# A change to a kernel

A Trainium2 kernel in raw Bass. Each change is traced through the code before it is run; then its result is given, and at the end why.

## The inputs

From the reference program:

~~~python
kernel_name = 'mk_cond_resid_d4_seqx_r2_c32cd9'
~~~

The reference program's inputs, by name, type and shape:

~~~text
x: float32 [2, 2048, 512]
cond_512: float32 [2, 256]
itok_BxS_0_999: int32 [2, 2048]
itok_BxS_0_4: int32 [2, 2048]
cond_64: float32 [2, 64]
fside_Bx32_0: float32 [2, 32]
mask_BxS_ik0: int32 [2, 2048]
L0_cond_k_aff_w: float32 [512, 256]
L0_cond_k_aff_b: float32 [512]
L0_cond_k_w: float32 [512, 512]
L0_cond_k_b: float32 [512]
L0_cond_o_aff_w: float32 [512, 256]
L0_cond_o_aff_b: float32 [512]
L0_cond_o_w: float32 [512, 512]
L0_cond_o_b: float32 [512]
L1_cond_W_dec: float32 [256, 15390]
L1_cond_b_dec: float32 [15390]
L1_cond_V: float32 [30, 512]
L2_cond_weight: float32 [512, 512]
L2_cond_bias: float32 [512]
L2_cond_affine_w: float32 [512, 256]
L2_cond_affine_b: float32 [512]
L3_cond_pw_g: float32 [500, 512]
L3_cond_pw_b: float32 [500, 512]
L3_cond_cp_g: float32 [5, 512]
L3_cond_cp_b: float32 [5, 512]
L3_cond_tm_g: float32 [5, 512]
L3_cond_tm_b: float32 [5, 512]
L3_cond_ms_g: float32 [3, 512]
L3_cond_ms_b: float32 [3, 512]
L3_cond_mem_W1: float32 [256, 512]
L3_cond_mem_b1: float32 [512]
L3_cond_mem_W2: float32 [512, 512]
L3_cond_mem_b2: float32 [512]
L3_cond_mem_g: float32 [512]
L3_cond_mem_be: float32 [512]
L3_cond_noi_W1: float32 [64, 512]
L3_cond_noi_b1: float32 [512]
L3_cond_noi_W2: float32 [512, 512]
L3_cond_noi_b2: float32 [512]
L3_cond_noi_g: float32 [512]
L3_cond_noi_be: float32 [512]
L3_cond_res_W1: float32 [32, 512]
L3_cond_res_b1: float32 [512]
L3_cond_res_W2: float32 [512, 512]
L3_cond_res_b2: float32 [512]
L3_cond_res_g: float32 [512]
L3_cond_res_be: float32 [512]
L3_cond_int_W1: float32 [3072, 512]
L3_cond_int_b1: float32 [512]
L3_cond_int_W2: float32 [512, 512]
L3_cond_int_b2: float32 [512]
L3_cond_int_g: float32 [512]
L3_cond_int_be: float32 [512]
L3_cond_aw: float32 [6]
~~~

## The kernel

This version passes the check below. Parts that the changes do not touch are left out, as marked.

~~~python
import numpy as np
import concourse.bass as bass
from concourse import mybir
from contextlib import ExitStack
F32 = mybir.dt.float32
F32R = mybir.dt.float32r
I32 = mybir.dt.int32
ALU = mybir.AluOpType
ACT = mybir.ActivationFunctionType
AX = mybir.AxisListType.X
B, N, F = 2, 2048, 512
P = 128
T = B * N // P
TB = N // P
C = F // P
H = 16
D = F // H
Q = P // D
PR = D // 2
S = 256
BIG = 2.0 ** 98
DEMOD_K, STYLE_O = range(2)
G = 4
WIDE = G * P
GROUPS = T // G
TABLE_BATCH, TABLE_COMP, TABLE_SCALE = 0, B, B + 5
TABLE = B + 5 + 3
LOW = 32
RANK = 30
MLPS = ("mem", "noi", "res")
MLP_ROWS = 3 * LOW
BLOCKS = ("h", "t", "m", "n", "r", "s")
def allocator(nc, ctx, sems):
    def sb(name, shape, dt=F32):
        return ctx.enter_context(nc.sbuf_tensor(name, shape, dt))
    def ps(name, shape):
        return ctx.enter_context(nc.psum_tensor(name, shape, F32))
    def sem(name):
        sems.append(nc.alloc_semaphore(name=name))
        return sems[-1]
    return sb, ps, sem
def staged(nc, stage, *args):
    sems = []
    stage(nc, sems, *args)
    nc.clear_and_free_semaphores(sems)
    nc.all_engine_barrier()
SOFTMAX = ("mx", "low", "e", "total", "rinv", "a", "at")
NORM = ("stats", "mean", "var", "rstd", "shift")
KEYS = ("scaled", "biased", "turned")
MIX = ("back", "styled", "turned")
def nth(links, link, k):
    return len(links) * (k - 1) + links.index(link) + 1
def later(t, n):
    return t >= n
def row(vector, partitions):
    return vector.rearrange("(a f) -> a f", a=1).to_broadcast((partitions, vector.shape[0]))
def styles_turned(nc, out, aff, cond):
    for i in range(C):
        for c in range(S // P):
            mm = nc.tensor.matmul(out[:, i, :], aff[:, c, i * P:(i + 1) * P], cond[:, c, :], start=c == 0, stop=c == S // P - 1)
    return mm
def square_sums(nc, out, wsq, stsq):
    for o in range(C):
        for c in range(C):
            mm = nc.tensor.matmul(out[:, o, :], wsq[:, c, o * P:(o + 1) * P], stsq[:, c, :], start=c == 0, stop=c == C - 1)
    return mm
def diagonals(nc, diag, ident, column):
    for c in range(C):
        last = nc.vector.tensor_scalar(diag[:, c, :], ident[:, :], column[:, c:c + 1], None, ALU.mult)
    return last
def raw_source(I, item):
    weight = I[item] if isinstance(item, str) else I["int_W1"][item * F:(item + 1) * F, :]
    return weight.rearrange("(c p) f -> p c f", p=P)
def flat(tile):
    return tile[:, :, :].rearrange("p c f -> p (c f)")
def order(engine):
# ... lines 77 to 109 left out
    for s in range(1, T + 2):
        yield "refine", s
def run_order(engine, attend, prepare, split, refine, lift=None, low_rank=None, chunk=None, begin=None, first_end=None):
    for kind, s in order(engine):
        if kind == "attend":
            attend(s, lambda o, s=s: 0 <= s - o < T)
            prepare(s)
        elif kind == "split":
            split(s)
        elif kind == "refine":
            refine(s, lambda o, s=s: 0 <= s - o < T)
        elif kind == "lift" and lift:
            lift(s)
        elif kind == "low_rank" and low_rank:
            low_rank(s)
        elif kind == "chunk" and chunk:
            chunk(0, s)
        elif kind == "begin" and begin:
            begin()
        elif kind == "first_end" and first_end:
            first_end(0, s)
SPLITS = ("x", "t", "h", "s", "out")
def body(nc, sems, I, A, M, ident, cond, style_t, demod_t, wv, table_t, u_dram, a_dram, x1_dram, out):
    out_tiles = out.rearrange("(t p) f -> t p f", p=P)
    U_AT, ROUNDS = 5, -(-RANK // Q)
    U_END = U_AT + 2 * (ROUNDS - 1)
    O_AT = 2 * G
    FOLD_AT = T - 3
    SECOND = GROUPS // B
    EARLY = range(4, 8)
    SEED_AT = 8
# ... lines 141 to 154 left out
    scale2, bias2, bias1, codes, ids = (tables[n] for n in ("scale2", "bias2", "bias1", "codes", "ids"))
    half, xt, fh, fl, z, y, x3s, xn, h1, tt, ss, h, g_out, f2, o, path, comp, scal = (
        M[n] for n in ("half", "xt", "fh", "fl", "z", "y", "x3s", "xn", "h1", "tt", "ss", "h", "g_out", "f2", "o", "path", "comp", "scal"))
    out_raw, a_stage, b2, gain, shift, id_rows, one_hot, pid = (
        M[n] for n in ("out_raw", "a_stage", "b2", "gain", "shift", "id_rows", "one_hot", "pid"))
# ... lines 160 to 181 left out
    with ExitStack() as ctx:
# ... lines 183 to 193 left out
        ps_y = ps("ps_y", [P, WIDE])
        tp = [ps(f"tp{i}", [P, C, P]) for i in range(3)]
        ps_3 = ps("ps_3", [P, F])
        ps_4 = ps("ps_4", [P, F])
        ps_z = ps("ps_z", [P, WIDE])
# ... lines 199 to 206 left out
        ps_style_o = (ps_t[:, :, :].rearrange("p c q -> p (c q)"), ps_v[:, :, :, :].rearrange("p a h c -> p (a h c)"))
        x3_turned = tp[0][:, :, :].rearrange("p c q -> p (c q)")
        ps_style = ps_x[:, 0:C * B].rearrange("p (c b) -> p c b", c=C)
        ps_last = ps_x[0:B * LOW, C * B:C * B + B]
# ... lines 211 to 267 left out
        x1_ready = sem("x1_ready")
        x1_stored = [sem(f"x1_stored{i}") for i in range(3)]
        dec_in = [sem(f"dec_in{i}") for i in range(2)]
        dec_used = sem("dec_used")
# ... lines 272 to 309 left out
        z_ready = sem("z_ready")
        v_done = sem("v_done")
        x2_ready = sem("x2_ready")
        l2_done = sem("l2_done")
        y_ready = sem("y_ready")
        yc_ready = sem("yc_ready")
        x3_ready = sem("x3_ready")
        x3s_ready = sem("x3s_ready")
        turned = {n: sem(f"{n}_turned") for n in names}
        hi_ready = {n: sem(f"{n}_hi_ready") for n in names}
        lo_ready = {n: sem(f"{n}_lo_ready") for n in names}
        xn_ready = sem("xn_ready")
        t_ready = sem("t_ready")
        s_ready = sem("s_ready")
        h1_ready = sem("h1_ready")
        h1b_ready = sem("h1b_ready")
        hn_ready = sem("hn_ready")
        h_ready = sem("h_ready")
        hot_ready = sem("hot_ready")
        l3x_done = sem("l3x_done")
        l3t_done = sem("l3t_done")
        l3_done = sem("l3_done")
        g_ready = sem("act_g_ready")
        l4_done = sem("l4_done")
        f2_ready = sem("f2_ready")
        fn_ready = sem("fn_ready")
        fg_ready = sem("fg_ready")
        o_ready = sem("o_ready")
        stored = sem("stored")
        applied = (xn_ready, hn_ready, fn_ready)
        block = ctx.enter_context(nc.Block())
        column_halves = (slice(0, F // 2), slice(F // 2, F))
        chunk_halves = (slice(0, C // 2), slice(C // 2, C))
        last_g = (tp[2], tp[1])
        def has_o(s):
            return 0 <= s - O_AT < T
        def u_round(s):
            r, odd = divmod(s - U_AT, 2)
            return r, not odd and 0 <= r < ROUNDS
        def ranks(r):
            return [(g, Q * r + g) for g in range(Q) if Q * r + g < RANK]
        def dec(r, g):
            return raw[2 * (r % 2) + g // 2][:, 2 * (g % 2):2 * (g % 2) + 2, :]
        def front(s):
            g, k = (s + 5) // G, (s + 5) % G
            return g, k, g < GROUPS
        @block.sync
        def _(sp):
            sp.dma_start(cond[:, :, :], I["cond_t"].rearrange("(c p) b -> p c b", p=P)).then_inc(style_k_in, 16)
            sp.dma_start(affs[0], I["aff_k_t"].rearrange("(c p) f -> p c f", p=P)).then_inc(style_k_in, 16)
            sp.dma_start(aff_kbt[:, :, :], I["aff_bt"]).then_inc(style_k_in, 16)
            sp.dma_start(x_in[0][:, :, :], I["x_turned"][0]).then_inc(x_landed[0], 16)
            sp.dma_start(pick[:, :], I["pick"]).then_inc(consts_in, 16)
            sp.dma_start(ident[:, :], I["ident"]).then_inc(consts_in, 16)
            sp.dma_start(at[0:2, 0:4, :].rearrange("p a b -> p (a b)"), I["mask_l"]).then_inc(consts_in, 16)
            sp.dma_start(e[0:2, :, :].rearrange("p a b -> p (a b)"), I["mask_r"]).then_inc(consts_in, 16)
            sp.dma_start(bias_k[:, :], row(I["k_b"], P)).then_inc(bias_in, 16)
            sp.dma_start(x_in[1][:, :, :], I["x_turned"][1]).then_inc(x_landed[1], 16)
            sp.dma_start(c64_wide[:, :], I["cond64_t"]).then_inc(mlp1_in, 16)
            sp.dma_start(c32_wide[:, :], I["fside_t"]).then_inc(mlp1_in, 16)
            sp.dma_start(mlp_w1[0], I["mem_W1"].rearrange("(c p) f -> p c f", p=P)).then_inc(mlp1_in, 16)
            sp.dma_start(mlp_w1[1], I["noi_W1"]).then_inc(mlp1_in, 16)
            sp.dma_start(mlp_w1[2], I["res_W1"]).then_inc(mlp1_in, 16)
            for i, dst in enumerate((vec_b1, vec_b2, vec_g, vec_be)):
                sp.dma_start(dst[0:MLP_ROWS, :], I["mlp_vectors"][i]).then_inc(vec_in, 16)
            sp.dma_start(aw[:, :], row(I["aw"], P)).then_inc(vec_in, 16)
            sp.dma_start(affs[1], I["aff_o_t"].rearrange("(c p) f -> p c f", p=P)).then_inc(aff_o_in, 16)
            sp.dma_start(aff_ob[:, :], row(I["aff_o_b"], P)).then_inc(vec_in, 16)
            sp.dma_start(bias_o[:, :], I["o_b_t"]).then_inc(bias_in, 16)
            sp.dma_start(mask_rows[:, :], I["mask_rows"]).then_inc(bias_in, 16)
            sp.dma_start(aff[:, :, :], I["aff_2_t"].rearrange("(c p) f -> p c f", p=P)).then_inc(aff_o_in, 16)
            sp.dma_start(aff_bt[:, :], I["aff_2_bt"]).then_inc(aff_o_in, 16)
            def residual(n):
                g, fo = divmod(n, G)
                if later(n, 3):
                    sp.wait_ge(x1_stored[n % 3], 16 * (n // 3))
                else:
                    sp.wait_ge(mlp_step, 6)
                sp.dma_start(xb[n % 3][:, :], I["x_wide"][g, fo]).then_inc(res_landed[n % 3], 16)
            def attend(s, has):
# ... lines 390 to 393 left out
                if has_o(s - 1):
                    n = s - 1 - O_AT
                    g, fo = divmod(n, G)
                    sp.wait_ge(x1_ready, n + 1)
                    sp.dma_start(x1_dram[g, :, fo, :], xb[n % 3][:, :]).then_inc(x1_stored[n % 3], 16)
                if s >= 0 and has(-2):
                    t = s + 2
# ... lines 401 to 421 left out
            def prepare(s):
# ... lines 423 to 476 left out
                if s == T + 4:
                    sp.wait_ge(mix_step, nth(MIX, "turned", T))
                    sp.wait_ge(mix_step, nth(MIX, "styled", T))
                    sp.wait_ge(scores_done, T)
                    sp.dma_start(out_raw[:, :, :], raw_source(I, "int_W2")).then_inc(out_raw_in, 16)
                    sp.wait_ge(mixed, T)
                    sp.dma_start(shift[:, :], row(I["int_be"], P)).then_inc(tables_in, 16)
            def split(n):
                if n == "s":
                    for p in range(3):
                        count = len(range(p, T, 3))
                        if p == (T - 1) % 3:
                            sp.wait_ge(x1_ready, T)
                            sp.dma_start(x1_dram[GROUPS - 1, :, C - 1, :], xb[p][:, :]).then_inc(x1_stored[p], 16)
                    sp.wait_ge(o_done, T)
                    for tile, src in ((b2, "int_b2"), (gain, "int_g")):
                        sp.dma_start(tile[:, :], row(I[src], P)).then_inc(tables_in, 16)
            def load(g):
                if later(g, 2):
                    sp.wait_ge(turned["x3"], G * (g - 1))
                    sp.wait_ge(lo_ready["x3"], G * (g - 1))
                else:
                    sp.wait_ge(mixed, T)
                sp.dma_start(xt[g % 2][:, :, :], x1_dram[g]).then_inc(x1_in[g % 2], 16)
            def refine(s, has):
                g, k, ahead = front(s)
                f = s - 2
                if has(0):
# ... lines 505 to 507 left out
                if k == 3 and g + 1 < GROUPS:
                    if g + 1 == GROUPS - 1:
                        for p in range(3):
                            sp.wait_ge(x1_stored[p], 16 * len(range(p, T, 3)))
                    load(g + 1)
                if has(2) and f < T - 1:
# ... lines 514 to 523 left out
                if k == 0 and g == SECOND:
                    for c in range(2, C):
                        sp.wait_ge(a_lo_ready, C + c - 1)
                        sp.dma_start(a_stage[c % 2][:, :], a_dram[:, c, :]).then_inc(a_back[c % 2], 16)
            run_order("SP", attend, prepare, split, refine)
            sp.wait_ge(stored, 16 * (T + 1))
        def product(out_ps, a, w, first=True, last=True):
            terms = [(x, w_, c) for c in range(C) for x, w_ in ((hi[a], w[0]), (hi[a], w[1]), (lo[a], w[0]))]
            for n, (x, w_, c) in enumerate(terms):
                mm = nc.tensor.matmul(out_ps[:, :], x[:, c, :], w_[:, c, :], start=first and n == 0, stop=last and n == len(terms) - 1)
            return mm
        def product_turned(out_ps, at_, w, x_hi, x_lo):
            terms = [(x, w_, c) for c in range(C) for x, w_ in ((x_hi, w[0]), (x_hi, w[1]), (x_lo, w[0]))]
            for n, (x, w_, c) in enumerate(terms):
                mm = nc.tensor.matmul(out_ps[:, :], w_[:, c, at_], x[:, c], start=n == 0, stop=n == len(terms) - 1)
            return mm
        def turn(src, bank):
            for c in range(C):
                mm = nc.tensor.transpose(bank[:, c, :], src[:, c * P:(c + 1) * P], ident[:, :])
            return mm
        @block.tensor
        def _(pe):
            def keep_busy(bank, count):
                for i in range(count):
                    nc.tensor.matmul(bank[:, 0:2 * P], ones, all_ones, start=True, stop=True)
# ... lines 549 to 552 left out
            def row_sum(wsq_):
                for c in range(C):
                    mm = nc.tensor.matmul(ps_x[LOW * c:LOW * c + LOW, :], sq_wide[:, c, :], wsq_[:, c, :], start=True, stop=True)
                return mm
            def mix(s):
                t, p = s - 3, (s + 1) % 2
# ... lines 559 to 569 left out
            def project_o(s):
                n = s - O_AT
                g, fo = divmod(n, G)
                pe.wait_ge(ol_ready, G * (g + 1))
                if later(n, 1):
                    pe.wait_ge(x1_ready, n)
                else:
                    pe.wait_ge(wsplit_lo[1], C)
                    pe.wait_ge(table_ready, 6)
                product_turned(ps_o, slice(fo * P, (fo + 1) * P), (wo_hi, wo_lo), oh[g % 2], ol[g % 2]).then_inc(o_done, 1)
            def column_sum():
                for c in range(C):
                    mm = nc.tensor.matmul(ps_first[:, c, :], row_sums[:, c * P:(c + 1) * P], pick[:, 0:B], start=True, stop=True)
                return mm
            pairs = ((xh, wk_hi), (xh, wk_lo), (xl, wk_hi))
            terms = [(x, w_, c) for c in range(C) for x, w_ in pairs]
            first_terms = [(x, w_, c) for x, w_ in pairs for c in range(C)]
            def k_products(some, first, last):
                for n, (x, w_, c) in enumerate(some):
                    mm = nc.tensor.matmul(ps_k[:, :], x[:, c, :], w_[:, c, :], start=first and n == 0, stop=last and n == len(some) - 1)
                return mm
            def attend(s, has):
                if has(2):
                    t, p = s - 2, s % 2
                    pe.wait_ge(k_step, nth(KEYS, "turned", t + 1))
                    if later(t, 1):
                        pe.wait_ge(v_ready, t)
# ... lines 597 to 628 left out
                if due:
                    pe.wait_ge(dec_in[r % 2], 16 * sum(len(ranks(i)) for i in range(r % 2, r + 1, 2)))
                    if later(r, 1):
                        pe.wait_ge(u_row_ready, r)
# ... lines 633 to 651 left out
            def table_product(item, n):
                held = raw[{2: 0, 3: 1, 0: 2, 4: 1, 5: 2, 1: 1}[item]]
                for c in range(C):
                    mm = nc.tensor.matmul(ps_tab[LOW * c:LOW * c + TABLE, :], table_t[:, item, c, :], held[:, c, :],
                                          start=n == 0, stop=n == 5)
                mm.then_inc(tab_used, 1)
# ... lines 658 to 670 left out
            def turn_rows(src, out_ps):
                for c in range(C):
                    mm = nc.tensor.transpose(out_ps[:, c, :], src[0:MLP_ROWS, c * P:(c + 1) * P], ident[0:MLP_ROWS, 0:MLP_ROWS])
                return mm
            def prepare(s):
                if s == -1:
# ... lines 677 to 801 left out
                if s == FOLD_AT + C:
# ... lines 803 to 805 left out
                    nc.tensor.matmul(ps_x[0:TABLE, :], fold[:, :], tab_part[:, :], start=True, stop=True).then_inc(fold_step, 1)
            def split(n):
                pass
            def chunk(g, fo):
# ... lines 810 to 833 left out
            def low_rank(g):
                pe.wait_ge(x1_lo_ready, g + 1)
                if later(g, 1):
                    pe.wait_ge(z_ready, g)
                else:
                    pe.wait_ge(a_sum_ready, 2 * C - 1)
                    pe.wait_ge(u_step, 10)
                for n, x in enumerate((fh, fl)):
                    for j in range(C):
                        mm = nc.tensor.matmul(ps_z[:, :], u_parts[:, g // SECOND, j, :], x[:, j, :],
                                              start=n == 0 and j == 0, stop=n == 1 and j == C - 1)
                mm.then_inc(u_done, 1)
            def turn_x3(b):
                q, i = divmod(b, G)
                pe.wait_ge(x3_ready, C * (q + 1))
                if later(b, 2):
                    pe.wait_ge(lo_ready["h"], b - 1)
                else:
                    pe.wait_ge(softmax_step, nth(SOFTMAX, "low", T))
                for j in range(C):
                    mm = nc.tensor.transpose(tp[0][:, j, :], xt[q % 2][:, j, i * P:(i + 1) * P], ident[:, :])
                mm.then_inc(turned["x3"], 1)
            def x_product(c):
                pe.wait_ge(lo_ready["x3"], c + 1)
                if later(c, 1):
                    pe.wait_ge(g_ready, c)
                else:
                    pe.wait_ge(w_lo_ready, 1)
                    pe.wait_ge(ol_ready, T)
                product(ps_3, "x3", Wt["x"], last=False).then_inc(l3x_done, 1)
            def turn_g(d):
                pe.wait_ge(g_ready, d + 1)
                if later(d, 1):
                    pe.wait_ge(lo_ready["g"], d)
                else:
                    pe.wait_ge(mix_step, nth(MIX, "back", T))
                turn(g_out, tp[2]).then_inc(turned["g"], 1)
            def last_out():
                pe.wait_ge(f2_ready, T - 1)
                pe.wait_ge(tables_in, 16 * 3)
                nc.tensor.matmul(ps_4[:, :], ident[:, :], b2[:, :], start=True, stop=False)
                pe.wait_ge(g_ready, T)
                pe.wait_ge(lo_ready["g"], T - 1)
                pe.wait_ge(lo_ready["s"], T)
                for bank, chunks in zip(last_g, chunk_halves):
                    for c in range(chunks.start, chunks.stop):
                        mm = nc.tensor.transpose(bank[:, c, :], g_out[:, c * P:(c + 1) * P], ident[:, :])
                    mm.then_inc(turned["g"], 1)
                for j, chunks in enumerate(chunk_halves):
                    pe.wait_ge(lo_ready["g"], T + j)
                    for c in range(chunks.start, chunks.stop):
                        for x, w in ((hi["g"], Wt["out"][0]), (hi["g"], Wt["out"][1]), (lo["g"], Wt["out"][0])):
                            mm = nc.tensor.matmul(ps_4[:, :], x[:, c, :], w[:, c, :], start=False, stop=c == C - 1 and x is lo["g"])
                mm.then_inc(l4_done, 1)
            def begin():
                turn_x3(0)
            def refine(s, has):
                g, k, ahead = front(s)
                b, c, d = s + 1, s, s - 1
                if s == 0:
                    chunk(g, k - 1)
                if has(-1) and b > 0:
                    turn_x3(b)
                if s == 1:
                    turn_g(0)
                if has(0):
                    pe.wait_ge(t_ready, c + 1)
                    if later(c, 1):
                        pe.wait_ge(lo_ready["s"], c)
                    else:
                        pe.wait_ge(v_ready, T)
                    turn(tt, tp[1]).then_inc(turned["t"], 1)
                if ahead and k >= 1 and s != 1:
                    chunk(g, k if s == 0 else k - 1)
                if d == T - 1:
# ... lines 909 to 914 left out
                if has(0):
# ... lines 916 to 918 left out
                    pe.wait_ge(lo_ready["t"], c + 1)
                    turn(ss, tp[1]).then_inc(turned["s"], 1)
                    pe.wait_ge(h_ready, c + 1)
                    if has(-1):
                        pe.wait_ge(xn_ready, b + 1)
                        pe.wait_ge(x3s_ready, b + 1)
                    turn(h, tp[0]).then_inc(turned["h"], 1)
                    if c == 0:
                        pe.wait_ge(w_lo_ready, 2)
                    product(ps_3, "t", Wt["t"], first=False, last=False).then_inc(l3t_done, 1)
                if ahead and k == 3:
                    chunk(g, 3)
                if has(1) and d < T - 1:
# ... lines 932 to 938 left out
                if has(0):
                    pe.wait_ge(lo_ready["s"], c + 1)
                    if c == 0:
                        pe.wait_ge(w_lo_ready, 3)
                    product(ps_3, "s", Wt["s"], first=False, last=False)
                if ahead and k == 0 and b > 0:
                    low_rank(g)
                if has(0):
                    pe.wait_ge(lo_ready["h"], c + 1)
                    if c == 0:
                        pe.wait_ge(w_lo_ready, 4)
                    product(ps_3, "h", Wt["h"], first=False, last=False)
                    pe.wait_ge(hot_ready, c + 1)
                    if c == 0:
                        pe.wait_ge(fold_step, 3)
                    nc.tensor.matmul(ps_3[:, :], one_hot[:, :], tab[:, :], start=False, stop=True).then_inc(l3_done, 1)
            run_order("PE", attend, prepare, split, refine, None, low_rank, chunk, begin)
        @block.scalar
        def _(act):
            def split_high(j, c):
                nc.scalar.activation((wk_hi, wo_hi)[j][:, c, :], w_raw[j][:, c, :], ACT.Copy).then_inc(wsplit_hi[j], 1)
# ... lines 960 to 964 left out
            def diagonal(dst, src):
                for q in range(Q):
                    g = slice(D * q, D * q + D)
                    last = nc.scalar.activation(dst[g, :, q, :], src[g, :, :], ACT.Copy)
                return last
            def high_o(t):
                g, j = divmod(t, G)
                act.wait_ge(mix_step, nth(MIX, "turned", t + 1))
                if g >= 2:
                    act.wait_ge(o_done, G * (g - 1))
                else:
                    act.wait_ge(wsplit_lo[g], C)
                    act.wait_ge(square_ready[g], C)
                nc.scalar.activation(oh[g % 2][:, :, j, :], ps_t[:, :, :], ACT.Copy).then_inc(oh_ready, 1)
            def attend(s, has):
# ... lines 980 to 996 left out
                if has(1):
                    t, p = s - 1, (s + 1) % 2
                    act.wait_ge(k_step, nth(KEYS, "turned", t + 1))
                    if later(t, 2):
                        act.wait_ge(scores_done, t - 1)
# ... lines 1002 to 1022 left out
            def prepare(s):
# ... lines 1024 to 1041 left out
                if s == 0:
                    for b in range(B):
                        act.wait_ge(wide_mm, b + 1)
                        nc.scalar.activation(bc[:, DEMOD_K, b, :], ps_diag[b], ACT.Copy).then_inc(demod_bc_ready, 1)
                        if b == 0:
                            act.wait_ge(mlp_step, 2)
                            nc.scalar.activation(mlp_h1[0:MLP_ROWS, :], mlp_h1[0:MLP_ROWS, :], ACT.Silu).then_inc(mlp_step, 1)
                    act.wait_ge(aw_step, 2)
                    nc.scalar.activation(aw_exp[:, :], aw_low[:, :], ACT.Exp).then_inc(aw_step, 1)
# ... lines 1051 to 1061 left out
                if s == 28:
                    act.wait_ge(u_step, 1)
                    act.wait_ge(tab_used, 6)
                    nc.scalar.activation(tab_part[:, :], ps_tab[:, :], ACT.Copy).then_inc(part_ready, 1)
            def split(n):
                w = Wt[n][0]
                if n == "x":
                    act.wait_ge(x_sum_ready, 3)
                    act.wait_ge(scores_done, T)
                    act.wait_ge(tab_used, 6)
                    nc.scalar.activation(w[:, :, :], raw[0][:, :, :], ACT.Copy).then_inc(w_hi_ready, 1)
                elif n == "t":
                    act.wait_ge(o_done, G * (GROUPS - 1))
                    act.wait_ge(raw_in[1], 16 * 3)
                    nc.scalar.activation(w[:, :, :], raw[1][:, :, :], ACT.Copy, scale=wv[:, 1:2]).then_inc(w_hi_ready, 1)
                elif n == "s":
                    act.wait_ge(o_done, T)
                    act.wait_ge(raw_in[2], 16 * 2)
                    nc.scalar.activation(w[:, :, :], raw[2][:, :, :], ACT.Copy, scale=wv[:, 5:6]).then_inc(w_hi_ready, 1)
                elif n == "h":
                    act.wait_ge(raw_in[3], 16 * 2)
                    act.wait_ge(w_lo_ready, 2)
                    nc.scalar.activation(w[:, :, :], raw[3][:, :, :], ACT.Copy, scale=wv[:, 0:1]).then_inc(w_hi_ready, 1)
                else:
                    act.wait_ge(out_raw_in, 16)
                    act.wait_ge(w_lo_ready, 3)
                    nc.scalar.activation(w[:, :, :], out_raw[:, :, :], ACT.Copy).then_inc(w_hi_ready, 1)
            def high(n, t, bank, used, count):
                act.wait_ge(turned[n], t + 1)
                if count > 0:
                    act.wait_ge(used, count)
                else:
                    act.wait_ge(o_done, T)
                nc.scalar.activation(hi[n][:, :, :], bank[:, :, :], ACT.Copy).then_inc(hi_ready[n], 1)
            def normalize(k, t, dst, src):
                act.wait_ge(norm_step[k], nth(NORM, "shift", t + 1) + (k == LN3 and t == T - 1))
                nc.scalar.activation(dst, src, ACT.Identity, bias=shift_n[:, k:k + 1], scale=rstd[:, k:k + 1]).then_inc(applied[k], 1)
            def second_high(j):
                act.wait_ge(a_back[j % 2], 16 * (j // 2 + 1))
                nc.scalar.activation(Wt["2"][0][:, j, :], a_stage[j % 2][:, :], ACT.Copy).then_inc(a_hi_ready, 1)
            def layer2_out(g, fo):
                n, b = C * g + fo, g // SECOND
                act.wait_ge(l2_done, n + 1)
                if later(n, 1):
                    act.wait_ge(x3_ready, n)
                else:
                    act.wait_ge(fold_step, 1)
                    act.wait_ge(const_ready, 4)
                nc.scalar.activation(y[:, :], ps_y[:, :], ACT.Identity, bias=bias2[:, fo, b:b + 1],
                                     scale=scale2[:, fo, b:b + 1]).then_inc(y_ready, 1)
            def lift(g):
                act.wait_ge(x1_in[g % 2], 16 * (g // 2 + 1))
                if later(g, 1):
                    act.wait_ge(l2_done, C * g)
                else:
                    act.wait_ge(k_done, T)
                nc.scalar.activation(fh[:, :, :], xt[g % 2][:, :, :], ACT.Copy).then_inc(x1_hi_ready, 1)
                if g == SECOND:
                    second_high(0)
                    second_high(1)
            def low_rank(g):
                act.wait_ge(u_done, g + 1)
                if later(g, 1):
                    act.wait_ge(v_done, C * g)
                else:
                    act.wait_ge(v_split, 2)
                    act.wait_ge(bias_mm, 2)
                nc.scalar.activation(z[:, :], ps_z[:, :], ACT.Copy).then_inc(z_hi_ready, 1)
                if g == SECOND:
                    second_high(2)
                    second_high(3)
            def silu(d):
                act.wait_ge(l3_done, d + 1)
                if later(d, 1):
                    act.wait_ge(turned["g"], d)
                else:
                    act.wait_ge(w_lo_ready, 5)
                nc.scalar.activation(g_out[:, :], ps_3[:, :], ACT.Silu).then_inc(g_ready, 1)
            def x3_high(b):
                q, i = divmod(b, G)
                act.wait_ge(l3x_done, b)
                nc.scalar.activation(hi["x3"][:, :, :], xt[q % 2][:, :, i * P:(i + 1) * P], ACT.Copy).then_inc(hi_ready["x3"], 1)
            def begin():
                act.wait_ge(x3_ready, C)
                act.wait_ge(a_stored[0], 16 * 2)
                act.wait_ge(a_stored[1], 16 * 2)
                nc.scalar.activation(hi["x3"][:, :, :], xt[0][:, :, 0:P], ACT.Copy).then_inc(hi_ready["x3"], 1)
                split("h")
                act.wait_ge(k_done, T)
                normalize(LN1, 0, xn[:, :], x3_turned)
            def refine(s, has):
                g, k, ahead = front(s)
                b, c, d, f = s + 1, s, s - 1, s - 2
                if b == 0:
                    low_rank(g)
                    split("s")
                if has(1) and d > 0:
                    silu(d)
                if s == 0:
                    layer2_out(g, k - 1)
                if has(0):
                    high("t", c, tp[1], l3_done, c)
                if d == T - 1:
                    for j, (bank, chunks) in enumerate(zip(last_g, chunk_halves)):
                        act.wait_ge(turned["g"], T + j)
                        act.wait_ge(l4_done, T - 1)
                        nc.scalar.activation(hi["g"][:, chunks, :], bank[:, chunks, :], ACT.Copy).then_inc(hi_ready["g"], 1)
                if has(2) and f < T - 1:
                    normalize(LN3, f, f2[:, :], f2[:, :])
                if f == T - 1:
                    act.wait_ge(norm_step[LN3], nth(NORM, "shift", T) + 1)
                    act.wait_ge(o_ready, T - 1)
                    for cols in column_halves:
                        nc.scalar.activation(f2[:, cols], ps_4[:, cols], ACT.Identity, bias=shift_n[:, LN3:LN3 + 1],
                                             scale=rstd[:, LN3:LN3 + 1]).then_inc(fn_ready, 1)
                if has(-1) and b > 0:
# ... lines 1178 to 1180 left out
                    normalize(LN1, b, xn[:, :], x3_turned)
                if ahead and k >= 1 and s != 0:
                    layer2_out(g, k - 1)
                if has(1) and d < T - 1:
                    high("g", d, tp[2], l4_done, d)
                if has(0):
                    high("s", c, tp[1], l3_done, c)
                if d == T - 1:
                    act.wait_ge(norm_step[LN3], nth(NORM, "var", T) + 1)
                    act.wait_ge(applied[LN3], T - 1)
                    nc.scalar.activation(rstd[:, LN3:LN3 + 1], inverse[:, :], ACT.Sqrt).then_inc(norm_step[LN3], 1)
                if ahead and k == 0 and g >= 2:
                    lift(g)
                if c == 0:
                    high("h", 0, tp[0], l3t_done, 1)
                    split("out")
                    x3_high(1)
                    nc.scalar.activation(inverse[:, :], half[:, :], ACT.Silu)
                    silu(0)
                if c == 1:
                    high("h", c, tp[0], l3t_done, c + 1)
                if has(-1):
                    act.wait_ge(h1b_ready, b + 1)
                    normalize(LN2, b, h1[:, :], h1[:, :])
                if ahead and k == 3:
                    layer2_out(g, 3)
                if has(0) and c > 1:
                    high("h", c, tp[0], l3t_done, c + 1)
                if has(-1) and b > 1:
                    x3_high(b)
                if ahead and k == 0 and b > 0:
                    low_rank(g)
            run_order("ACT", attend, prepare, split, refine, lift, low_rank, layer2_out, begin)
        @block.vector
        def _(dve):
# ... lines 1216 to 1224 left out
            def style_of(j, sums, step):
                dve.wait_ge(style_step, step)
                nc.vector.tensor_tensor(style_t[:, j, :, :], sums, aff_kbt[:, j, :].unsqueeze(2).to_broadcast((P, C, B)),
                                        ALU.add).then_inc(style_step, 1)
                dve.wait_ge(style_step, step + 1)
                nc.vector.tensor_tensor(sq_wide[:, :, 0:B], style_t[:, j, :, :], style_t[:, j, :, :], ALU.mult).then_inc(style_step, 1)
            def split_low(j, c):
                dve.wait_ge(wsplit_hi[j], c + 1)
                nc.vector.tensor_tensor((wk_lo, wo_lo)[j][:, c, :], w_raw[j][:, c, :], (wk_hi, wo_hi)[j][:, c, :].bitcast(F32),
                                        ALU.subtract).then_inc(wsplit_lo[j], 1)
# ... lines 1235 to 1241 left out
            def low_o(t):
                g, j = divmod(t, G)
                dve.wait_ge(oh_ready, t + 1)
                nc.vector.tensor_tensor(ol[g % 2][:, :, j, :], ps_t[:, :, :], oh[g % 2][:, :, j, :].bitcast(F32), ALU.subtract).then_inc(ol_ready, 1)
            def x1_end(s):
                n = s - O_AT
                g, fo = divmod(n, G)
                b = g * G // TB
                dve.wait_ge(o_done, n + 1)
                dve.wait_ge(xb_ready, n + 1)
                if n == 0:
                    dve.wait_ge(demod_ready, 3)
                nc.vector.scalar_tensor_tensor(xb[n % 3][:, :], ps_o[:, :], demod_t[:, 1, fo, b:b + 1], xb[n % 3][:, :],
                                               ALU.mult, ALU.add).then_inc(x1_ready, 1)
            def attend(s, has):
# ... lines 1257 to 1267 left out
                if has(3):
                    t = s - 3
                    dve.wait_ge(mixed, t + 1)
                    if later(t, 1):
                        dve.wait_ge(mix_step, nth(MIX, "turned", t))
                    nc.vector.transpose(om[:, :].rearrange("p (h a c) -> p h a c", h=H, c=2),
                                        ps_v[:, :, :, :].rearrange("p a h c -> p h a c")).then_inc(mix_step, 1)
# ... lines 1275 to 1290 left out
                if has(0):
                    dve.wait_ge(k_done, s + 1)
                    if later(s, 1):
                        dve.wait_ge(k_step, nth(KEYS, "turned", s))
                    if s % TB == 0:
                        dve.wait_ge(demod_bc_ready, s // TB + 1)
# ... lines 1297 to 1323 left out
            def fold_low(c):
                dve.wait_ge(a_hi_ready, c + 1)
                nc.vector.tensor_tensor(Wt["2"][1][:, c, :], a_buf[0][:, :], Wt["2"][0][:, c, :].bitcast(F32),
                                        ALU.subtract).then_inc(a_lo_ready, 1)
            def fold_sum(b, c):
                dve.wait_ge(a_mm, 2 * c + b + 1)
                if later(c, 1):
                    if b == 0:
                        dve.wait_ge(a_lo_ready, c)
                    else:
                        dve.wait_ge(a_stored[(c - 1) % 2], 16 * ((c + 1) // 2))
                nc.vector.scalar_tensor_tensor(a_buf[b][:, :], raw[3][:, c, :], style2[:, c, b:b + 1], (ps_x, ps_u)[b][:, :],
                                               ALU.mult, ALU.add).then_inc(a_sum_ready, 1)
            def split_u(b):
                rows = ps_turned[:, :, b * LOW:(b + 1) * LOW]
                for k in range(3):
                    nc.vector.tensor_copy(u_parts[:, b, :, k * LOW:(k + 1) * LOW], rows).then_inc(u_step, 1)
                dve.wait_ge(u_step, 2 + 4 * b + 3)
                nc.vector.tensor_tensor(u_parts[:, b, :, 3 * LOW:4 * LOW], rows, u_parts[:, b, :, 0:LOW].bitcast(F32),
                                        ALU.subtract).then_inc(u_step, 1)
            def table_rows_t(n):
                dve.wait_ge(rows_turned, n + 1)
                if n == 0:
                    dve.wait_ge(aw_step, 6)
                for j, item in enumerate(((0, 1, 5), (2, 3, 4))[n]):
                    nc.vector.tensor_scalar(table_t[:, item, :, :], ps_rows_t[:, :, LOW * j:LOW * j + TABLE], wv[:, item:item + 1], None,
                                            ALU.mult).then_inc(table_ready, 1)
# ... lines 1351 to 1363 left out
            def prepare(s):
# ... lines 1365 to 1476 left out
                if s == FOLD_AT + C:
# ... lines 1478 to 1480 left out
                    nc.vector.tensor_tensor(tab[LOW:LOW + TABLE, :], ps_x[0:TABLE, :], tab[0:TABLE, :].bitcast(F32), ALU.subtract).then_inc(fold_step, 1)
            def split(n):
                dve.wait_ge(w_hi_ready, SPLITS.index(n) + 1)
                w_hi, w_lo = Wt[n]
                if n == "h":
                    dve.wait_ge(w_lo_ready, 2)
                if n == "out":
                    dve.wait_ge(w_lo_ready, 4)
                if n in block_of:
                    item = block_of[n]
                    nc.vector.scalar_tensor_tensor(flat(w_lo), flat(staged_raw[n]), wv[:, item:item + 1], flat(w_hi).bitcast(F32),
                                                   ALU.mult, ALU.subtract).then_inc(w_lo_ready, 1)
                else:
                    nc.vector.tensor_tensor(flat(w_lo), flat(staged_raw[n]), flat(w_hi).bitcast(F32), ALU.subtract).then_inc(w_lo_ready, 1)
            def low(n, t, bank):
                dve.wait_ge(hi_ready[n], t + 1)
                nc.vector.tensor_tensor(lo[n][:, :, :], bank[:, :, :], hi[n][:, :, :].bitcast(F32), ALU.subtract).then_inc(lo_ready[n], 1)
            def moments(k, t, src):
                if later(t, 1):
                    dve.wait_ge(norm_step[k], nth(NORM, "mean", t))
                nc.vector.bn_stats(stats[:, k, :], src).then_inc(norm_step[k], 1)
                dve.wait_ge(norm_step[k], nth(NORM, "stats", t + 1))
                if later(t, 1):
                    dve.wait_ge(norm_step[k], nth(NORM, "shift", t))
                nc.vector.bn_aggr(mean_var[:, k, :], stats[:, k, :]).then_inc(norm_step[k], 1)
                dve.wait_ge(norm_step[k], nth(NORM, "mean", t + 1))
                if later(t, 1):
                    dve.wait_ge(norm_step[k], nth(NORM, "rstd", t))
                nc.vector.tensor_scalar(var_eps[:, k:k + 1], mean_var[:, k, 1:2], 1e-5, None, ALU.add).then_inc(norm_step[k], 1)
            def shifts(k, t):
                dve.wait_ge(norm_step[k], nth(NORM, "rstd", t + 1) + (k == LN3 and t == T - 1))
                if later(t, 1):
                    dve.wait_ge(applied[k], t)
                nc.vector.tensor_scalar(shift_n[:, k:k + 1], mean_var[:, k, 0:1], rstd[:, k:k + 1], -1.0, ALU.mult, ALU.mult).then_inc(norm_step[k], 1)
            def layer1_end(g, fo):
                n, b = C * g + fo, g // SECOND
                dve.wait_ge(v_done, n + 1)
                if n == 0:
                    dve.wait_ge(const_ready, 4)
                nc.vector.scalar_tensor_tensor(xt[g % 2][:, fo, :], ps_v2[:, :], bias1[:, fo, b:b + 1], xt[g % 2][:, fo, :],
                                               ALU.add, ALU.add).then_inc(x2_ready, 1)
            def second_low(j):
                dve.wait_ge(a_hi_ready, C + j + 1)
                nc.vector.tensor_tensor(Wt["2"][1][:, j, :], a_stage[j % 2][:, :], Wt["2"][0][:, j, :].bitcast(F32),
                                        ALU.subtract).then_inc(a_lo_ready, 1)
            def layer2_end(g, fo):
                n = C * g + fo
                dve.wait_ge(y_ready, n + 1)
                nc.vector.tensor_scalar(y[:, :], y[:, :], 256.0, -256.0, ALU.min, ALU.max).then_inc(yc_ready, 1)
                dve.wait_ge(yc_ready, n + 1)
                dve.wait_ge(x2_ready, n + 1)
                nc.vector.tensor_tensor(xt[g % 2][:, fo, :], y[:, :], xt[g % 2][:, fo, :], ALU.add).then_inc(x3_ready, 1)
            def lift(g):
                dve.wait_ge(x1_hi_ready, g + 1)
                nc.vector.tensor_tensor(fl[:, :, :], xt[g % 2][:, :, :], fh[:, :, :].bitcast(F32), ALU.subtract).then_inc(x1_lo_ready, 1)
            def low_rank(g):
                dve.wait_ge(z_hi_ready, g + 1)
                nc.vector.tensor_tensor(z[32:64, :], ps_z[32:64, :], z[32:64, :].bitcast(F32), ALU.subtract).then_inc(z_ready, 1)
                if g == SECOND:
                    second_low(2)
                    second_low(3)
            def layer_ends(g, fo):
                if fo != 2:
                    layer1_end(g, fo)
                layer2_end(g, fo)
            def x3_low(b):
                q, i = divmod(b, G)
                dve.wait_ge(hi_ready["x3"], b + 1)
                nc.vector.tensor_tensor(lo["x3"][:, :, :], xt[q % 2][:, :, i * P:(i + 1) * P], hi["x3"][:, :, :].bitcast(F32),
                                        ALU.subtract).then_inc(lo_ready["x3"], 1)
            def first_norm(b):
                dve.wait_ge(turned["x3"], b + 1)
                moments(LN1, b, x3_turned)
                if b in (1, 2):
                    low("t", b - 1, tp[1])
                if later(b, 4):
                    dve.wait_ge(o_ready, b - 3)
                elif b >= 1:
                    for p in range(3):
                        dve.wait_ge(x1_stored[p], 16 * len(range(p, T, 3)))
                else:
                    dve.wait_ge(mixed, T)
                    dve.wait_ge(at_diag_ready, T)
                    dve.wait_ge(tables_in, 16)
                nc.vector.tensor_tensor(x3s[b % 4][:, :], x3_turned, shift[:, :], ALU.add).then_inc(x3s_ready, 1)
                shifts(LN1, b)
            def hot(c):
                dve.wait_ge(rows_in, 16 * (c + 1))
                if later(c, 1):
                    dve.wait_ge(l3_done, c)
                nc.vector.tensor_scalar(one_hot[:, :], id_rows[:, :], codes[:, 0:1], None, ALU.is_equal).then_inc(hot_ready, 1)
            def begin():
                first_norm(0)
                x3_low(0)
            def refine(s, has):
                g, k, ahead = front(s)
                b, c, d, f = s + 1, s, s - 1, s - 2
                if has(2):
                    shifts(LN3, f)
                if f == T - 1:
                    dve.wait_ge(tables_in, 16 * 3)
                    dve.wait_ge(stored, 16 * f)
                    for j, cols in enumerate(column_halves):
                        dve.wait_ge(fn_ready, T + j)
                        nc.vector.tensor_tensor(f2[:, cols], f2[:, cols], gain[:, cols], ALU.mult).then_inc(fg_ready, 1)
                        dve.wait_ge(fg_ready, T + j)
                        nc.vector.tensor_tensor(o[:, cols], f2[:, cols], x3s[f % 4][:, cols], ALU.add).then_inc(o_ready, 1)
                if s == 0:
                    layer1_end(g, k - 1)
                if has(-1) and b > 0:
                    first_norm(b)
                if c == 0:
                    split("s")
                if has(0) and c > 1:
                    low("t", c, tp[1])
                if ahead and k >= 1:
                    if s != 0:
                        layer1_end(g, k - 1)
                    layer2_end(g, k - 1)
                if has(1) and d < T - 1:
                    low("g", d, tp[2])
                if d == T - 1:
                    for j, (bank, chunks) in enumerate(zip(last_g, chunk_halves)):
                        dve.wait_ge(hi_ready["g"], T + j)
                        nc.vector.tensor_tensor(lo["g"][:, chunks, :], bank[:, chunks, :], hi["g"][:, chunks, :].bitcast(F32),
                                                ALU.subtract).then_inc(lo_ready["g"], 1)
                if has(0):
                    low("s", c, tp[1])
                if c == 0:
                    split("h")
                    low("h", 0, tp[0])
                    hot(0)
                    split("out")
                    x3_low(1)
                if b == 0:
                    low_rank(g)
                if c == 1:
                    low("h", c, tp[0])
                if has(-1):
                    dve.wait_ge(h1b_ready, b + 1)
                    moments(LN2, b, h1[:, :])
                if has(0) and c > 0:
                    hot(c)
                if has(-1):
                    shifts(LN2, b)
                if ahead and k == 0 and g >= 2:
                    lift(g)
                if ahead and k == 3:
                    layer1_end(g, 3)
                    layer2_end(g, 3)
                if has(0) and c > 1:
                    low("h", c, tp[0])
                if k == 0 and g == SECOND:
                    second_low(0)
                    second_low(1)
                if d == T - 1:
                    dve.wait_ge(l4_done, T)
                    moments(LN3, d, ps_4[:, :])
                if has(1) and d < T - 1:
                    dve.wait_ge(l4_done, d + 1)
                    if later(d, 1):
                        dve.wait_ge(o_ready, d)
                    else:
                        dve.wait_ge(tables_in, 16 * 3)
                    nc.vector.tensor_tensor(f2[:, :], ps_4[:, :], b2[:, :], ALU.add).then_inc(f2_ready, 1)
                    dve.wait_ge(f2_ready, d + 1)
                    moments(LN3, d, f2[:, :])
                if d == T - 1:
                    dve.wait_ge(norm_step[LN3], nth(NORM, "var", T))
                    nc.vector.reciprocal(inverse[:, :], var_eps[:, LN3:LN3 + 1]).then_inc(norm_step[LN3], 1)
                if has(-1) and b > 1:
                    x3_low(b)
                if ahead and k == 0 and b > 0:
                    low_rank(g)
            run_order("DVE", attend, prepare, split, refine, lift, low_rank, layer_ends, begin, layer1_end)
        @block.gpsimd
        def _(pool):
# ... lines 1658 to 1694 left out
            def prepare(s):
# ... lines 1696 to 1726 left out
                if s == 28:
                    pool.wait_ge(demod2_step, 4)
                    nc.gpsimd.tensor_tensor(scale2[:, :, :], vareps[:, :, :], minus_half[:, :, :], ALU.pow).then_inc(demod2_step, 1)
            def split(n):
                pass
            def power(k, t):
                pool.wait_ge(norm_step[k], nth(NORM, "var", t + 1))
                if later(t, 1):
                    pool.wait_ge(norm_step[k], nth(NORM, "shift", t))
                    pool.wait_ge(applied[k], t)
                nc.gpsimd.tensor_tensor(rstd[:, k:k + 1], var_eps[:, k:k + 1], half[:, :], ALU.pow).then_inc(norm_step[k], 1)
            def refine(s, has):
                b, d, f, ahead = s + 1, s - 1, s - 2, s + 2
                if has(-1) and b not in (1, 2):
                    power(LN1, b)
# ... lines 1742 to 1744 left out
                if has(-1):
# ... lines 1746 to 1753 left out
                    if later(b, 1):
                        pool.wait_ge(turned["t"], b)
                    else:
                        pool.wait_ge(scores_done, T)
# ... lines 1758 to 1760 left out
                    if later(b, 1):
                        pool.wait_ge(turned["s"], b)
                    nc.gpsimd.tensor_tensor(ss[:, :], xn[:, :], scal[:, :], ALU.mult).then_inc(s_ready, 1)
                if has(2) and f < T - 1:
                    pool.wait_ge(fg_ready, f + 1)
                    pool.wait_ge(x3s_ready, f + 1)
                    if later(f, 1):
                        pool.wait_ge(stored, 16 * f)
                    nc.gpsimd.tensor_tensor(o[:, :], f2[:, :], x3s[f % 4][:, :], ALU.add).then_inc(o_ready, 1)
                if has(-1):
                    pool.wait_ge(hn_ready, b + 1)
                    if later(b, 1):
                        pool.wait_ge(turned["h"], b)
                    nc.gpsimd.tensor_tensor(h[:, :], h1[:, :], comp[:, 0:F], ALU.mult).then_inc(h_ready, 1)
                if ahead in (1, 2):
                    power(LN1, ahead)
                if has(-2):
                    if later(ahead, 1):
                        pool.wait_ge(path_in, 16 * ahead)
                        pool.wait_ge(comp_in, 16 * ahead)
                        pool.wait_ge(scal_in, 16 * ahead)
                    else:
                        pool.wait_ge(small_in, 16 * 8)
                    nc.gpsimd.tensor_copy(pid[:, :], ids[:, :, ahead]).then_inc(pid_ready, 1)
                    pool.wait_ge(pid_ready, ahead + 1)
                    if later(ahead, 1):
                        pool.wait_ge(h1b_ready, ahead)
                        pool.wait_ge(s_ready, ahead)
                        pool.wait_ge(t_ready, ahead)
                        pool.wait_ge(h_ready, ahead)
                    else:
                        pool.wait_ge(k_step, nth(KEYS, "turned", T))
                        pool.wait_ge(mixed, T)
                        pool.wait_ge(at_diag_ready, T)
                    for dst, table, k, landed in ((path, "path", 0, path_in), (comp, "comp", 1, comp_in), (scal, "scale", 2, scal_in)):
                        nc.gpsimd.indirect_dma_start(dst[:, :], None, I[table], bass.IndirectOffsetOnAxis(pid[:, k:k + 1], 0)).then_inc(landed, 16)
                if has(1) and d < T - 1:
                    power(LN3, d)
            run_order("POOL", attend, prepare, split, refine)
def program(nc, I, out):
    x1_dram = nc.dram_tensor("x1_dram", (GROUPS, P, C, WIDE), F32, kind="Internal").ap()
    u_dram = nc.dram_tensor("u_dram", (RANK, B, F), F32, kind="Internal").ap()
    a_dram = nc.dram_tensor("a_dram", (P, C, F), F32, kind="Internal").ap()
    with ExitStack() as ctx:
# ... lines 1805 to 1813 left out
        A, M = {}, {}
# ... lines 1815 to 1902 left out
        x3s = [sb("x3s0", [P, F])]
# ... lines 1904 to 1915 left out
def kernel(x, cond_512, itok_BxS_0_999, itok_BxS_0_4, cond_64, fside_Bx32_0, mask_BxS_ik0, **w):
# ... lines 1917 to 1920 left out
    columns = np.tile(sign, F // P)
# ... lines 1922 to 1986 left out
    I = {k: nc.dram_tensor(f"in_{k}", a.shape, mybir.dt.from_np(a.dtype), kind="ExternalInput").ap() for k, a in arrays.items()}
    out = nc.dram_tensor("out", (B * N, F), F32, kind="ExternalOutput").ap()
# ... lines 1989 to 1992 left out
~~~

## The check

Each version is built for the chip and then run in the instruction-level simulator with its race detector on. The run must end, and the outputs must be finite and agree with the reference within bounds. A version can fail by a data race, a semaphore race, a deadlock, NaN or inf, wrong values, a read of memory that it has not written, or a refusal by the build. The simulator fills memory that was never written with NaN and refuses most reads of bytes that still belong to an earlier tile.

## Change 1, to the kernel above

~~~diff
--- before.py
+++ after.py
@@ -343,6 +343,8 @@
         last_g = (tp[2], tp[1])
         def has_o(s):
             return 0 <= s - O_AT < T
+        def g_rows(d):
+            return x3s[3][:, :] if d == 0 else g_out[:, :]
         def u_round(s):
             r, odd = divmod(s - U_AT, 2)
             return r, not odd and 0 <= r < ROUNDS
@@ -867,7 +869,7 @@
                     pe.wait_ge(lo_ready["g"], d)
                 else:
                     pe.wait_ge(mix_step, nth(MIX, "back", T))
-                turn(g_out, tp[2]).then_inc(turned["g"], 1)
+                turn(g_rows(d), tp[2]).then_inc(turned["g"], 1)
             def last_out():
                 pe.wait_ge(f2_ready, T - 1)
                 pe.wait_ge(tables_in, 16 * 3)
@@ -1135,8 +1137,11 @@
                 if later(d, 1):
                     act.wait_ge(turned["g"], d)
                 else:
+                    for p in range(3):
+                        act.wait_ge(x1_stored[p], 16 * len(range(p, T, 3)))
+                if d == 1:
                     act.wait_ge(w_lo_ready, 5)
-                nc.scalar.activation(g_out[:, :], ps_3[:, :], ACT.Silu).then_inc(g_ready, 1)
+                nc.scalar.activation(g_rows(d), ps_3[:, :], ACT.Silu).then_inc(g_ready, 1)
             def x3_high(b):
                 q, i = divmod(b, G)
                 act.wait_ge(l3x_done, b)
@@ -1553,6 +1558,8 @@
                 moments(LN1, b, x3_turned)
                 if b in (1, 2):
                     low("t", b - 1, tp[1])
+                if b == 3:
+                    dve.wait_ge(turned["g"], 1)
                 if later(b, 4):
                     dve.wait_ge(o_ready, b - 3)
                 elif b >= 1:
@@ -1593,7 +1600,9 @@
                     split("s")
                 if has(0) and c > 1:
                     low("t", c, tp[1])
-                if ahead and k >= 1:
+                if c == 1:
+                    split("out")
+                elif ahead and k >= 1:
                     if s != 0:
                         layer1_end(g, k - 1)
                     layer2_end(g, k - 1)
@@ -1606,11 +1615,13 @@
                                                 ALU.subtract).then_inc(lo_ready["g"], 1)
                 if has(0):
                     low("s", c, tp[1])
+                if c == 1:
+                    layer1_end(g, k - 1)
+                    layer2_end(g, k - 1)
                 if c == 0:
                     split("h")
                     low("h", 0, tp[0])
                     hot(0)
-                    split("out")
                     x3_low(1)
                 if b == 0:
                     low_rank(g)
~~~

### Trace

1. The hunks, in order.
 - `g_rows(d)`: a new helper giving `x3s[3]` for d = 0 and `g_out` otherwise.
 - `turn_g`: TensorE transposes `g_rows(d)` into `tp[2]`, still incrementing `turned["g"]`.
 - `silu`: d = 0 now waits on the three `x1_stored`. The wait on `w_lo_ready` 5 moves to d = 1, and the output becomes `g_rows(d)`.
 - `first_norm`: VectorE waits `turned["g"]` 1 at b = 3.
 - VectorE `refine`, first spot: at c = 1 `split("out")` takes the place of the two layer ends.
 - VectorE `refine`, second spot: at c = 1 the layer ends come after `low("s", c, tp[1])`, and `split("out")` is removed from c = 0.

2. Constants: T = 32, GROUPS = 8, SECOND = 4. `front(0)` = (1, 1), `front(1)` = (1, 2), `front(2)` = (1, 3).

3. Operands of the new buffer. `x3s` starts as `[sb("x3s0", [P, F])]`, and `x3s[b % 4]` is used as a [128, 512] tensor against `x3_turned` of 512 columns. A [128, 512] output therefore fits the Silu, and `turn` slices `src[:, c * P:(c + 1) * P]` four times inside 512. The source dtype matters for the transpose with `ident`. The allocator defaults to F32, and VectorE adds `x3s` without a bitcast, so the operand is like `g_out`. Lines 1904 to 1915, which place `x3s[1]` to `x3s[3]`, are left out.

4. What may still hold the bytes of `x3s[3]` when `silu(0)` writes them? `first_norm` for b = 1, 2, 3 waits `x1_stored[p], 16 * len(range(p, T, 3))` before writing `x3s[1..3]`. The only printed DMA readers behind those semaphores are the stores out of `xb[0..2]`. The counts are 11, 11 and 10 stores, so the waits are 176, 176 and 160. `silu(0)` takes the same three waits. The last store, n = 31, is on p = 1, issued in SP's `split("s")` after `x1_ready` 32. Reuse of a slot passes through `residual`'s wait on its `x1_stored`, so no two DMAs are in flight on one of these semaphores, and a full count means the store finished, as the Trainium skill's page on DMA requires. The write follows the last `xb` read.

5. Can that wait stall ScalarE? VectorE already needs the same values in `first_norm(1)`, refine(0), and ScalarE passes `normalize(LN1, 1, ...)` in refine(0), which needs that function's `shifts`. The values are reached before `silu(0)` comes up.

6. Readers and the next writer of `x3s[3]`. TensorE: at s = 1 `turn_g(0)` waits `g_ready` 1, then transposes and increments `turned["g"]` to 1. VectorE at s = 2 runs `first_norm(3)`, which waits `turned["g"]` 1 before `x3s[3] = x3_turned + shift`. TensorE completes matmuls in program order, and the increment sits on the last of the four transposes, so all reads are done. At b = 7 the older `o_ready` 4 wait protects the sum for f = 3. The read-then-overwrite pair is ordered.

7. Does the b = 3 wait close a cycle? `turn_g(0)` needs `g_ready` 1, from the end of ScalarE's refine(0), and `mix_step` for T. Before it TensorE runs `turn_x3(2)`, which needs `lo_ready["h"]` 1 from VectorE's refine(0). Nothing there comes from VectorE's refine(2), so there is no cycle.

8. `g_out` and `out_raw`. The old `w_lo_ready` 5 wait kept the first `g_out` write behind VectorE's read of `out_raw` in `split("out")`. The first `g_out` write is now `silu(1)`, in ScalarE's refine(2), and it has both `turned["g"]` 1 and `w_lo_ready` 5. The fifth increment is `split("out")`: VectorE splits in the order x, t, s, h, out, giving 1 to 5. So `g_out` is still written after the split.

9. Does `split("out")` at c = 1 have what it waits for? It needs `w_hi_ready` 5, from ScalarE's `split("out")` in refine(0), whose own waits are `out_raw_in` 16 and `w_lo_ready` 3. VectorE gives 3 with `split("s")` in refine(0). It also needs `w_lo_ready` 4, from its own `split("h")` in refine(0). All come earlier, and `silu(1)` waits on it only from refine(2).

10. The first product with `Wt["out"]`. Lines 932 to 938 are left out, so a wait on `w_lo_ready` 5 there cannot be seen. If there is one, VectorE reaches the split after `first_norm(2)`. That needs `turned["x3"]` 3, `turned["t"]` 2 through `high("t", 1)`, and GpSimd's power, none of which follows TensorE's out product. If there is none, the product needs the low part of g: `low("g", 0, tp[2])` is issued after `split("out")` on VectorE, which the skill calls a strict FIFO, so `lo_ready["g"]` 1 comes behind the split.

11. Other writes that the old chain held behind `w_lo_ready` 5. `high("g", 0)` on ScalarE in refine(1) writes `hi["g"]` and can now overlap `split("out")`. Would `hi["g"]` share bytes with `out_raw`? Its printed first-use wait is `o_done` T, while `g_out` carried the split's wait. `hi["g"]`'s placement is in left-out lines, so only the printed guard can be used, and it points to other storage. `f2` is written by VectorE after the split, and `o` by GpSimd after `fg_ready` 1, later still. Buffers such as `tt`, `ss` and `h` were already in use before the old position.

12. The delayed layer ends. In refine(0) TensorE issues `chunk(1, 0)` and `chunk(1, 1)`. In refine(1) the `s != 1` test skips its chunk; in refine(2) come `chunk(1, 2)` and `chunk(1, 3)`. VectorE's `layer1_end(1, 1)`, n = 5, now follows `low("s", 1)`. That low needs `turned["s"]` 2, hence lo t 2 and `s_ready` 2. The preceding `low("g", 0)` needs ScalarE's `high("g", 0)`, issued after `layer2_out(1, 1)`, which waits `l2_done` 6 and `x3_ready` 5. The latter is `layer2_end(1, 0)`, in VectorE's refine(0). No printed line in TensorE's refine(1) wants `x2_ready` 6 or `x3_ready` 6; `layer2_out(1, 2)` wants it in refine(2). The order of n stays 4, 5, 6, so the counts are unchanged. Lines 916 to 918 are left out; with both chunks already issued, the printed sequence leaves no chunk for them.

13. PSUM. `silu(0)` reads `ps_3` after `l3_done` 1 as before, and `x_product(1)` waits `g_ready` 1. The early `g_ready` moves the next product forward behind the same guard. `tp[2]` keeps `turned["g"]`, then `hi_ready["g"]`, then `lo_ready["g"]`. No bank gains an unguarded visitor.

14. Values. d = 0 goes through the same Silu and transposes, and `last_out` reads `g_out` only for d = 31. The clamp and sums of layer 2 are only moved.

15. Weighing. No certain fault was found. The riskiest new access is the ScalarE write of `x3s[3]`, closed before by `act.wait_ge(x1_stored[p], 16 * len(range(p, T, 3)))` and after by `dve.wait_ge(turned["g"], 1)`. The remaining doubt is a hidden alias of `x3s[3]` or `hi["g"]`, which would show as a data race. The forecast is a pass.

Verdict before the run: it passes the check (chance of passing: 82 in 100).

### Result

The version passed the check.

## Why change 1 passed

A near version deadlocked:

~~~text
DeadlockException: Deadlock detected!
simulate(): machine quiescent with 7 timeline(s) still parked — deadlock:
  Core 0: ACT waits for DVE, DVE waits for ACT.
  Core 0: ACT is stuck at I-8034 (Activation, kernel.py:1139): w_lo_ready (Sem201) is 4 and must be >= 5. DVE I-10303 (TensorTensor, kernel.py:1494) would add 1, but comes 6 instructions after I-10293, where DVE is stuck.
  Core 0: DVE is stuck at I-10293 (TensorTensor, kernel.py:1497): t_hi_ready (Sem229) is 1 and must be >= 2. ACT I-8040 (Activation, kernel.py:1095) would add 1, but comes 4 instructions after I-8034, where ACT is stuck; 30 more instructions would add to it.
[cut]
~~~

From that version to this one:

~~~diff
--- before.py
+++ after.py
@@ -344,4 +344,6 @@
         def has_o(s):
             return 0 <= s - O_AT < T
+        def g_rows(d):
+            return x3s[3][:, :] if d == 0 else g_out[:, :]
         def u_round(s):
             r, odd = divmod(s - U_AT, 2)
@@ -868,5 +870,5 @@
                 else:
                     pe.wait_ge(mix_step, nth(MIX, "back", T))
-                turn(g_out, tp[2]).then_inc(turned["g"], 1)
+                turn(g_rows(d), tp[2]).then_inc(turned["g"], 1)
             def last_out():
                 pe.wait_ge(f2_ready, T - 1)
@@ -1136,6 +1138,9 @@
                     act.wait_ge(turned["g"], d)
                 else:
+                    for p in range(3):
+                        act.wait_ge(x1_stored[p], 16 * len(range(p, T, 3)))
+                if d == 1:
                     act.wait_ge(w_lo_ready, 5)
-                nc.scalar.activation(g_out[:, :], ps_3[:, :], ACT.Silu).then_inc(g_ready, 1)
+                nc.scalar.activation(g_rows(d), ps_3[:, :], ACT.Silu).then_inc(g_ready, 1)
             def x3_high(b):
                 q, i = divmod(b, G)
@@ -1554,4 +1559,6 @@
                 if b in (1, 2):
                     low("t", b - 1, tp[1])
+                if b == 3:
+                    dve.wait_ge(turned["g"], 1)
                 if later(b, 4):
                     dve.wait_ge(o_ready, b - 3)
~~~

The sensitive place is the wait for `split("out")`, which change 1 moves on VectorE from refine(0) to refine(1). There it stands behind `first_norm(2)`, whose `low("t", b - 1, tp[1])` needs `t_hi_ready` 2. ScalarE adds that in `high("t", c, tp[1], l3_done, c)` of refine(1).

In the near version `silu(0)`, in ScalarE's refine(0), still had `act.wait_ge(w_lo_ready, 5)`. The message shows the cycle. ScalarE is stuck at I-8034 with `w_lo_ready` 4. Its fifth increment is VectorE's I-10303, behind I-10293, which waits for `t_hi_ready` 2. That comes from I-8040, behind I-8034.

Here `if d == 1:` moves the wait to `silu(1)` in ScalarE's refine(2), after `high("t", 1)`. The first g no longer needs it, because `g_rows(0)` is `x3s[3]`. `silu(0)` takes the same three `x1_stored` waits that `first_norm` takes before its own first writes of `x3s[1]` to `x3s[3]`. `g_out` is first written by `silu(1)`, still behind the split.

The rule comes from the code and the message: an engine's wait must not need an increment that stands behind something the same engine issues later.

The trace in hindsight. The forecast was right. Steps 9 and 10 decided it: `silu(1)` waits "only from refine(2)", and `split("out")` needs `turned["t"]` 2 "through `high("t", 1)`", which ScalarE issues in refine(1).

Step 7 has a slip: `g_ready` 1 "from the end of ScalarE's refine(0)". `silu(0)` stands in the `if c == 0:` block, and `normalize(LN2, 1)` follows it. The conclusion stands.

The counts 11, 11, 10 and 176, 176, 160 recount correctly.

Left-out lines or a guess carried steps 3, 4, 8 and 11 (placement of `x3s[3]`, of `g_out` against `out_raw`, and of `hi["g"]`), step 10 (the out product) and step 12 (the line that raises `l2_done` is not printed; that it is in `chunk` is inferred). The pass settles these for the simulator, not for the chip.

To carry over. When a step is moved later on one engine, check every wait on another engine that needs its increment: that wait must come after whatever that engine itself issues that the moved step now stands behind. If a buffer's first write carried the wait, check what guards the substitute buffer.
